# A change to a kernel

A Trainium2 kernel in Tile. Each change is traced through the code before it is run; then its result is given, and at the end why.

## The inputs

The reference program's inputs, by name, type and shape:

~~~text
L0_attn_x: float32 [4, 2048, 256]
L0_attn_w_qkv: float32 [768, 256]
L0_attn_w_out: float32 [256, 256]
L0_ffn_w_router: float32 [8, 256]
L0_ffn_w_gate: float32 [512, 256]
L0_ffn_w_down: float32 [8, 256, 512]
L0_c: float32 [4, 256]
L0_wmod: float32 [256, 1536]
~~~

## The kernel

This version passes the check below.

~~~python
import math
from contextlib import ExitStack
import concourse.bass as bass
import concourse.tile as tile
from concourse import mybir
from concourse.masks import make_block_diagonal, make_identity, make_upper_triangular
from concourse._compat import with_exitstack
F32 = mybir.dt.float32
AF = mybir.ActivationFunctionType
ALU = mybir.AluOpType
AX = mybir.AxisListType
P = 128
NB, L, D = 4, 2048, 256
DH = 16
NE = 8
HID = 512
N = NB * L
CAP = math.ceil(N / NE * 1.25)
G = 512
NT = G // P
GPB = L // G
NH = D // P
HPH = P // DH
NF = HID // P
LN_EPS = 1e-5
DEN_EPS = 1e-6
GATE_EPS = 1e-6
I32 = mybir.dt.int32
SLOTS = NE * CAP
O_GB, O_CW, O_TOK, W = D, 2 * D, 2 * D + NE, 2 * D + NE + 4
FAR = 65536.0
TPE = CAP // P
BLOCKS = [(i, min(4, TPE - i)) for i in range(0, TPE, 4)]
@with_exitstack
def adaln_block(ctx: ExitStack, tc, x, wqkvT, woutT, wrT, wgT, wdT, cT, wmod, out):
    nc = tc.nc
    PSUM = bass.MemoryType.PSUM
    const = ctx.enter_context(tc.tile_pool(name="const", bufs=1))
    ps = ctx.enter_context(tc.tile_pool(name="ps", bufs=2, space=PSUM))
    tokens = ctx.enter_context(ExitStack())
    xpool = tokens.enter_context(tc.tile_pool(name="xpool", bufs=4))
    def bank(name):
        return ps.tile([P, 512], F32, tag="bank", name=name)
    xg = x.rearrange("(g j p) d -> g p j d", p=P, j=NT)
    og = out.rearrange("(g j p) d -> g p j d", p=P, j=NT)
    xs = {}
    def load_x(g):
        xs[g] = xpool.tile([P, NT, D], F32, tag="x", name=f"x_{g}")
        nc.sync.dma_start(xs[g], xg[g])
    ident = const.tile([P, P], F32, name="ident")
    make_identity(nc, ident)
    tri = const.tile([P, P], F32, name="tri")
    make_upper_triangular(nc, tri, 1.0, diag=True)
    bd = const.tile([P, P], F32, name="bd")
    make_block_diagonal(nc, bd, DH)
    ones = const.tile([P, P], F32, name="ones")
    nc.gpsimd.memset(ones, 1.0)
    ones_g = const.tile([P, G], F32, name="ones_g")
    nc.gpsimd.memset(ones_g, 1.0)
    hsel = const.tile([P, HPH], F32, name="hsel")
    nc.gpsimd.memset(hsel, 1.0)
    nc.gpsimd.affine_select(
        out=hsel, in_=hsel, compare_op=ALU.is_ge, fill=0.0, base=0,
        pattern=[[-DH, HPH]], channel_multiplier=1,
    )
    nc.gpsimd.affine_select(
        out=hsel, in_=hsel, compare_op=ALU.is_ge, fill=0.0, base=DH - 1,
        pattern=[[DH, HPH]], channel_multiplier=-1,
    )
    par = const.tile([P, 2], F32, name="par")
    for q in range(2):
        nc.vector.tensor_reduce(par[:, q : q + 1], hsel[:, q::2], AX.X, ALU.add)
    tri8 = const.tile([P, NE, NE], F32, name="tri8")
    nc.gpsimd.memset(tri8, 1.0)
    nc.gpsimd.affine_select(
        out=tri8, in_=tri8, compare_op=ALU.is_gt, fill=0.0, base=0,
        pattern=[[1, NE], [-1, NE]], channel_multiplier=0,
    )
    hpick = const.tile([P, NH, 32], F32, name="hpick")
    nc.gpsimd.memset(hpick, 0.0)
    for h in range(NH):
        nc.gpsimd.tensor_copy(hpick[:, h, h * HPH : (h + 1) * HPH], hsel)
    spread = const.tile([P, NT, NH * HPH, DH], F32, name="spread")
    nc.gpsimd.memset(spread, 1.0)
    for j in range(NT):
        for s in (1, -1):
            nc.gpsimd.affine_select(
                out=spread[:, j], in_=spread[:, j], compare_op=ALU.is_ge, fill=0.0, base=-32 * j * s,
                pattern=[[-s, NH * HPH], [0, DH]], channel_multiplier=s,
            )
    mhalf = const.tile([P, NT], F32, name="mhalf")
    nc.gpsimd.memset(mhalf, -0.5)
    vpads = []
    for i in range(2):
        vp = const.tile([P, NT, D // 32, 3, DH], F32, name=f"vpad{i}")
        nc.vector.memset(vp, 0.0)
        vpads.append(vp)
    slots = tc.dram_tile([SLOTS, W], F32, name="slots")
    free = const.tile([P, W], F32, name="free")
    nc.gpsimd.memset(free, 0.0)
    nc.gpsimd.memset(free[:, O_TOK : O_TOK + 1], FAR)
    tok0 = const.tile([P, NT], F32, name="tok0")
    nc.gpsimd.iota(tok0, pattern=[[P, NT]], base=0, channel_multiplier=1, allow_small_or_imprecise_dtypes=True)
    eoff = const.tile([P, NE], F32, name="eoff")
    nc.gpsimd.iota(eoff, pattern=[[CAP, NE]], base=-1, channel_multiplier=0, allow_small_or_imprecise_dtypes=True)
    wqkv_sb = const.tile([P, NH, 3 * D], F32, name="wqkv_sb")
    wout_sb = const.tile([P, NH, D], F32, name="wout_sb")
    wr_sb = const.tile([P, NH, NE], F32, name="wr_sb")
    wg_sb = const.tile([P, NH, HID], F32, name="wg_sb")
    wr32 = const.tile([P, NH, 32], F32, name="wr32")
    nc.gpsimd.memset(wr32, 0.0)
    modc = const.tile([P, 4, NH, NB], F32, name="modc")
    gab = const.tile([P, NB, 2, D], F32, name="gab")
    scb = const.tile([P, NB, 2, D], F32, name="scb")
    with tc.tile_pool(name="setup", bufs=1) as sp:
        c_sb = sp.tile([P, NH, NB], F32, name="c_sb")
        wmod_sb = sp.tile([P, NH, 6 * D], F32, name="wmod_sb")
        nc.scalar.dma_start(c_sb, cT.rearrange("(k p) b -> p k b", p=P))
        nc.scalar.dma_start(wmod_sb, wmod.rearrange("(k p) m -> p k m", p=P))
        load_x(0)
        nc.scalar.dma_start(wqkv_sb, wqkvT.rearrange("(k p) m -> p k m", p=P))
        nc.scalar.dma_start(wout_sb, woutT.rearrange("(k p) m -> p k m", p=P))
        nc.scalar.dma_start(wr_sb, wrT.rearrange("(k p) m -> p k m", p=P))
        nc.scalar.dma_start(wg_sb, wgT.rearrange("(k p) m -> p k m", p=P))
        load_x(1)
        th = sp.tile([P, NH, NB], F32, name="th_c")
        nc.scalar.activation(th, c_sb, AF.Tanh, scale=0.5)
        sc = sp.tile([P, NH, NB], F32, name="sc")
        nc.vector.scalar_tensor_tensor(sc, th, 1.0, c_sb, ALU.add, ALU.mult)
        nc.vector.tensor_scalar(sc, sc, 0.5, None, ALU.mult)
        sc_rep = sp.tile([P, NH * NB, P], F32, name="sc_rep")
        nc.vector.tensor_copy(
            sc_rep, sc.rearrange("p k b -> p (k b)").unsqueeze(2).to_broadcast([P, NH * NB, P])
        )
        pc = bank("pc")
        for i, m in enumerate((0, 1, 3, 4)):
            for h in range(NH):
                o = (i * NH + h) * NB
                for k in range(NH):
                    nc.tensor.matmul(
                        pc[:, o : o + NB],
                        wmod_sb[:, k, m * D + h * P : m * D + (h + 1) * P],
                        sc[:, k, :],
                        start=(k == 0),
                        stop=(k == NH - 1),
                    )
        nc.vector.tensor_copy(modc.rearrange("p a h b -> p (a h b)"), pc[:, : 4 * NH * NB])
        nc.vector.tensor_scalar(modc[:, 1::2], modc[:, 1::2], 1.0, None, ALU.add)
        nc.gpsimd.tensor_copy(wr32[:, :, :NE], wr_sb)
        for b in range(NB):
            pg = bank(f"pg_{b}")
            for i, m in enumerate((2, 5)):
                for k in range(NH):
                    nc.tensor.matmul(
                        pg[:, i * D : (i + 1) * D],
                        sc_rep[:, k * NB + b, :],
                        wmod_sb[:, k, m * D : (m + 1) * D],
                        start=(k == 0),
                        stop=(k == NH - 1),
                    )
            sgn = sp.tile([P, 2 * D], F32, tag="sgn", name=f"sgn_{b}")
            nc.vector.tensor_scalar(sgn, pg, 0.0, 2.0, ALU.is_ge, ALU.mult)
            neg = sp.tile([P, 2 * D], F32, tag="neg", name=f"neg_{b}")
            nc.vector.tensor_scalar(neg, pg, -1.0, 0.25, ALU.mult, ALU.max)
            nc.vector.tensor_tensor(neg, neg, pg, ALU.max)
            nc.vector.scalar_tensor_tensor(
                gab[:, b].rearrange("p a d -> p (a d)"), sgn, -1.0, neg, ALU.add, ALU.mult
            )
            pg = bank(f"pg2_{b}")
            for i, m in enumerate((3, 4)):
                for k in range(NH):
                    nc.tensor.matmul(
                        pg[:, i * D : (i + 1) * D],
                        sc_rep[:, k * NB + b, :],
                        wmod_sb[:, k, m * D : (m + 1) * D],
                        start=(k == 0),
                        stop=(k == NH - 1),
                    )
            nc.vector.tensor_copy(scb[:, b, 0, :], pg[:, :D])
            nc.vector.tensor_scalar(scb[:, b, 1, :], pg[:, D:], 1.0, None, ALU.add)
    ps_sc = tokens.enter_context(tc.tile_pool(name="ps_sc", bufs=1, space=PSUM))
    ps_o = tokens.enter_context(tc.tile_pool(name="ps_o", bufs=1, space=PSUM))
    ps_st = tokens.enter_context(tc.tile_pool(name="ps_st", bufs=1, space=PSUM))
    w1 = tokens.enter_context(tc.tile_pool(name="w1", bufs=1))
    w2 = tokens.enter_context(tc.tile_pool(name="w2", bufs=2))
    w4 = tokens.enter_context(tc.tile_pool(name="w4", bufs=4))
    small = tokens.enter_context(tc.tile_pool(name="small", bufs=2))
    hrows = []
    for i in range(2):
        hr = w1.tile([P, NT, W], F32, name=f"hrow{i}")
        nc.gpsimd.memset(hr[:, :, O_TOK:], 0.0)
        hrows.append(hr)
    def after(later, earlier):
        for e in earlier:
            tc.add_manual_dep(
                later.ins, e.ins.name, mybir.DependencyInfo(mybir.DependencyClass.Sync, mybir.DependencyReason.DATA),
                reason="rows in DRAM",
            )
    def apart(inst, group, join=True):
        tc.declare_no_dep(inst.ins, group=group, query=mybir.DependencyQuery.ANY_SYNC, reason="different rows")
        if join:
            tc.add_to_no_dep_group(group, inst.ins)
    G_ = {}
    def stats(g, which, j, src):
        if j == 0:
            G_[f"st{which}"] = small.tile([P, NT, 6], F32, tag=f"st{which}", name=f"st{which}_{g}")
        nc.vector.bn_stats(G_[f"st{which}"][:, j, :], src[:, j, :])
    def spread_of(g, which):
        n = f"{which}_{g}"
        st = G_.pop(f"st{which}")
        mv = small.tile([P, NT, 2], F32, tag=f"mv{which}", name=f"mv{n}")
        for j in range(NT):
            nc.vector.bn_aggr(mv[:, j, :], st[:, j, :])
        ve = small.tile([P, NT], F32, tag=f"ve{which}", name=f"ve{n}")
        nc.vector.tensor_scalar(ve, mv[:, :, 1], LN_EPS, None, ALU.add)
        rstd = small.tile([P, NT], F32, tag=f"rstd{which}", name=f"rstd{n}")
        nc.gpsimd.tensor_tensor(rstd, ve, mhalf, ALU.pow)
        G_["mr", which] = mv, rstd
    def normalise(g, which, src):
        n = f"{which}_{g}"
        mv, rstd = G_.pop(("mr", which))
        nmr = small.tile([P, NT], F32, tag=f"nmr{which}", name=f"nmr{n}")
        nc.vector.scalar_tensor_tensor(nmr, mv[:, :, 0], -1.0, rstd, ALU.mult, ALU.mult)
        xn = w1.tile([P, NT, D], F32, tag=f"xn{which}", name=f"xn{n}")
        for j in range(NT):
            nc.scalar.activation(
                xn[:, j, :], src[:, j, :], AF.Identity, bias=nmr[:, j : j + 1], scale=rstd[:, j : j + 1]
            )
        G_[f"xn{which}", g] = xn
    def to_features(g, which, m):
        b = g // GPB
        xn = G_.pop((f"xn{which}", g))
        hT = w1.tile([P, NH, G], F32, tag=f"hT{which}", name=f"hT{which}_{g}")
        for h in range(NH):
            pt = bank(f"pt{which}_{g}_{h}")
            for j in range(NT):
                nc.tensor.transpose(pt[:, j * P : (j + 1) * P], xn[:, j, h * P : (h + 1) * P], ident)
            nc.scalar.activation(
                hT[:, h, :], pt, AF.Identity,
                bias=modc[:, m, h, b : b + 1], scale=modc[:, m + 1, h, b : b + 1],
            )
        G_[f"hT{which}", g] = hT
    def project(g, name, h, o, bufs):
        if h == 0:
            G_[name, g] = w2.tile([P, NH, G], F32, tag=name, name=f"{name}_{g}", bufs=bufs)
        hT, dst = G_["hTa", g], G_[name, g]
        pq = bank(f"p{name}_{g}_{h}")
        for k in range(NH):
            nc.tensor.matmul(
                pq, wqkv_sb[:, k, o + h * P : o + (h + 1) * P], hT[:, k, :], start=(k == 0), stop=(k == NH - 1)
            )
        ex = w2.tile([P, G], F32, tag="ex", name=f"ex{name}_{g}_{h}")
        nc.scalar.activation(ex, pq, AF.Exp)
        re = w2.tile([P, G], F32, tag="re", name=f"re{name}_{g}_{h}")
        nc.scalar.activation(re, pq, AF.Relu)
        nc.vector.scalar_tensor_tensor(dst[:, h, :], ex, 1.0, re, ALU.min, ALU.add)
    def values(g, j):
        hT, vp = G_["hTa", g], vpads[g % 2]
        pv = bank(f"pv_{g}_{j}")
        for i in range(2):
            for k in range(NH):
                nc.tensor.matmul(
                    pv[:, i * D : (i + 1) * D],
                    hT[:, k, (j + i) * P : (j + i + 1) * P],
                    wqkv_sb[:, k, 2 * D : 3 * D],
                    start=(k == 0),
                    stop=(k == NH - 1),
                )
        for i in range(2):
            nc.scalar.copy(
                vp[:, j + i, :, 0::2, :],
                pv[:, i * D : (i + 1) * D].rearrange("p (a q e) -> p a q e", q=2, e=DH),
            )
    def keys_by_token(g):
        kT = G_["k", g]
        kk = G_["kk", g] = w2.tile([P, NT, NH, P], F32, tag="kk", name=f"kk_{g}")
        for j in range(0, NT, 2):
            pk = bank(f"pk_{g}_{j}")
            for i in range(2):
                for h in range(NH):
                    nc.tensor.transpose(
                        pk[:, (i * NH + h) * P : (i * NH + h + 1) * P],
                        kT[:, h, (j + i) * P : (j + i + 1) * P],
                        ident,
                    )
            nc.scalar.copy(kk[:, j : j + 2].rearrange("p j h s -> p (j h s)"), pk)
    def running_keys(g):
        kT = G_["k", g]
        zc = w2.tile([P, NH, G], F32, tag="zc", name=f"zc_{g}")
        for h in range(NH):
            nc.vector.tensor_tensor_scan(
                zc[:, h, :], ones_g, kT[:, h, :],
                0.0 if g % GPB == 0 else G_["zc", g - 1][:, h, G - 1 : G],
                ALU.mult, ALU.add,
            )
        G_["zc", g] = zc
        G_.pop(("zc", g - 1), None)
    def times_keys(g, h):
        if h == 0:
            G_["zq", g] = w1.tile([P, NH, G], F32, tag="zq", name=f"zq_{g}")
        nc.gpsimd.tensor_tensor(G_["zq", g][:, h, :], G_["zc", g][:, h, :], G_["q", g][:, h, :], ALU.mult)
    def denominators(g):
        zq = G_.pop(("zq", g))
        pd = bank(f"pd_{g}")
        for h in range(NH):
            for j in range(NT):
                nc.tensor.matmul(
                    pd[32 * j : 32 * j + 32, :P], hpick[:, h, :], zq[:, h, j * P : (j + 1) * P],
                    start=(h == 0), stop=(h == NH - 1),
                )
        den = small.tile([P, P], F32, tag="den", name=f"den_{g}")
        nc.vector.tensor_scalar(den, pd[:, :P], DEN_EPS, None, ALU.max)
        rden = small.tile([P, P], F32, tag="rden", name=f"rden_{g}")
        nc.vector.reciprocal(rden, den)
        G_["rden", g] = rden
    def scaled_q(g):
        rden, qT = G_.pop(("rden", g)), G_.pop(("q", g))
        qs = w2.tile([P, NH, G], F32, tag="qs", name=f"qs_{g}")
        qeo = w2.tile([P, NH, 2, G], F32, tag="qeo", name=f"qeo_{g}")
        for h in range(NH):
            pr = bank(f"pr_{g}_{h}")
            for j in range(NT):
                nc.tensor.matmul(
                    pr[:, j * P : (j + 1) * P],
                    spread[:, j, h * HPH : (h + 1) * HPH, :].rearrange("p a e -> p (a e)"), rden,
                    start=True, stop=True,
                )
            nc.vector.tensor_tensor(qs[:, h, :], qT[:, h, :], pr, ALU.mult)
            for q in range(2):
                nc.scalar.activation(qeo[:, h, q, :], qs[:, h, :], AF.Copy, scale=par[:, q : q + 1])
        G_["qs", g], G_["qeo", g] = qs, qeo
    def scores(g, j):
        kT, qeo = G_["k", g], G_["qeo", g]
        cols = slice(j * P, (j + 1) * P)
        psc = ps_sc.tile([P, 4, NH, 2, P], F32, tag="psc", name=f"psc_{g}_{j}")
        for h in range(NH):
            for a in range(4):
                r = 32 * a
                nc.tensor.matmul(
                    psc[:, a, h], kT[r : r + 32, h, cols], qeo[r : r + 32, h, :, cols],
                    start=True, stop=True,
                )
        for m in range(2):
            at = w4.tile([P, 2 * NH * 2, P], F32, tag="at", name=f"at_{g}_{j}_{m}")
            masked = nc.vector.tensor_tensor(
                at,
                psc[:, 2 * m : 2 * m + 2].rearrange("p i h q t -> p (i h q) t"),
                tri.unsqueeze(1).to_broadcast([P, 2 * NH * 2, P]),
                ALU.mult,
            )
            G_["at", g, j, m] = at.rearrange("p (i h q) t -> p i h q t", i=2, h=NH)
        return masked
    def keep_state(g, j):
        if g % GPB == 0 and j == 0:
            G_["s_acc"] = w1.tile([P, NH, P], F32, tag="s_acc", name=f"s_acc_{g}")
        pst, vp, s_acc = ps_st.tile([P, 512], F32, tag="pst", name=f"pst_{g}_{j}"), vpads[g % 2], G_["s_acc"]
        for h in range(NH):
            nc.tensor.matmul(
                pst[:, h * P : (h + 1) * P], G_["kk", g][:, j, h, :], vp[:, j, h * 4 : h * 4 + 4, 0::2, :],
                start=True, stop=True,
            )
        flat = s_acc.rearrange("p h e -> p (h e)")
        if g % GPB == 0 and j == 0:
            nc.vector.tensor_copy(flat, pst[:, : NH * P])
        else:
            nc.vector.tensor_tensor(flat, flat, pst[:, : NH * P], ALU.add)
        s_msk = w2.tile([P, NH, P], F32, tag="s_msk", name=f"s_msk_{g}_{j}")
        nc.gpsimd.tensor_tensor(s_msk, s_acc, bd.unsqueeze(1).to_broadcast([P, NH, P]), ALU.mult)
        G_["s_new"] = s_msk
    def from_state(g, j):
        po = G_["po", g, j] = ps_o.tile([P, 512], F32, tag="po", name=f"po_{g}_{j}")
        if g % GPB == 0 and j == 0:
            return
        for h in range(NH):
            nc.tensor.matmul(
                po[:, h * P : (h + 1) * P], G_["s_old"][:, h, :], G_["qs", g][:, h, j * P : (j + 1) * P],
                start=(h == 0), stop=False,
            )
    def attend(g, j):
        po, vp = G_.pop(("po", g, j)), vpads[g % 2]
        att = [G_.pop(("at", g, j, m)) for m in range(2)]
        first = g % GPB == 0 and j == 0
        for h in range(NH):
            for q in range(2):
                for a in range(4):
                    nc.tensor.matmul(
                        po[32 * a : 32 * a + 32, h * P : (h + 1) * P],
                        vp[:, j, h * 4 + a, q : q + 2, :],
                        att[a // 2][:, a % 2, h, q, :],
                        start=(first and q == 0),
                        stop=(q == 1 and (first or h == NH - 1)),
                    )
        oT = w2.tile([P, NH, P], F32, tag="oT", name=f"oT_{g}_{j}")
        nc.scalar.copy(oT.rearrange("p h t -> p (h t)"), po[:, : NH * P])
        G_["oT", g, j] = oT
    def project_out(g, j):
        b = g // GPB
        if g % GPB == 0 and j == 0:
            wob = G_["wob"] = w1.tile([P, NH, D], F32, tag="wob", name=f"wob_{g}")
            for h in range(NH):
                nc.gpsimd.tensor_tensor(wob[:, h, :], wout_sb[:, h, :], gab[:, b, 0, :], ALU.mult)
        oT, xt = G_.pop(("oT", g, j)), xs[g]
        pw = bank(f"pw_{g}_{j}")
        for h in range(NH):
            nc.tensor.matmul(pw[:, :D], oT[:, h, :], G_["wob"][:, h, :], start=(h == 0), stop=(h == NH - 1))
        nc.vector.tensor_tensor(xt[:, j, :], xt[:, j, :], pw[:, :D], ALU.add)
        stats(g, "m", j, xt)
    to_slots, added = [], []
    def second_norm(g):
        b = g // GPB
        xt = xs[g]
        added.append(nc.sync.dma_start(og[g], xt))
        hr = hrows[g % 2]
        if g % GPB < 2:
            nc.gpsimd.tensor_copy(
                hr[:, :, O_GB : O_GB + D], gab[:, b, 1, :].unsqueeze(1).to_broadcast([P, NT, D])
            )
        nc.gpsimd.tensor_scalar(hr[:, :, O_TOK], tok0, float(g * G), None, ALU.add)
    def row_inputs(g, j):
        b = g // GPB
        h2 = hrows[g % 2][:, j, :D]
        nc.gpsimd.tensor_tensor(h2, G_["xm", g][:, j, :], scb[:, b, 1, :], ALU.mult)
        nc.gpsimd.tensor_tensor(h2, h2, scb[:, b, 0, :], ALU.add)
    def logits(g):
        hT = G_.pop(("hTm", g))
        pl = bank(f"pl_{g}")
        for k in range(NH):
            for j in range(NT):
                nc.tensor.matmul(
                    pl[32 * j : 32 * j + 32, :P], wr32[:, k, :], hT[:, k, j * P : (j + 1) * P],
                    start=(k == 0), stop=(k == NH - 1),
                )
        lgT = small.tile([P, P], F32, tag="lgT", name=f"lgT_{g}")
        nc.scalar.copy(lgT, pl[:, :P])
        G_["lgT", g] = lgT
    state = {}
    def ranks(g):
        lt = bank(f"lt_{g}")
        nc.tensor.transpose(lt[:, :P], G_.pop(("lgT", g)), ident)
        lg = lt[:, :P].rearrange("p (j e) -> p j e", j=NT)[:, :, :NE]
        def wide(t):
            return t.unsqueeze(2).to_broadcast([P, NT, NE])
        mx = small.tile([P, NT], F32, tag="mx", name=f"mx_{g}")
        nc.vector.tensor_reduce(mx, lg, AX.X, ALU.max)
        gt_ = small.tile([P, NT, NE], F32, tag="gates", name=f"gates_{g}")
        nc.vector.tensor_tensor(gt_, lg, wide(mx), ALU.subtract)
        nc.scalar.activation(gt_, gt_, AF.Exp)
        sm = small.tile([P, NT], F32, tag="sm", name=f"sm_{g}")
        nc.vector.tensor_reduce(sm, gt_, AX.X, ALU.add)
        nc.vector.reciprocal(sm, sm)
        nc.vector.tensor_tensor(gt_, gt_, wide(sm), ALU.mult)
        shape = [P, NT, NE, NE]
        other = gt_.unsqueeze(2).to_broadcast(shape)
        own = gt_.unsqueeze(3).to_broadcast(shape)
        ahead = small.tile(shape, F32, tag="ahead", name=f"ahead_{g}")
        nc.vector.tensor_tensor(ahead, other, own, ALU.is_gt)
        tie = small.tile(shape, F32, tag="tie", name=f"tie_{g}")
        nc.vector.tensor_tensor(tie, other, own, ALU.is_equal)
        nc.vector.tensor_tensor(tie, tie, tri8.unsqueeze(1).to_broadcast(shape), ALU.mult)
        nc.vector.tensor_tensor(ahead, ahead, tie, ALU.add)
        mask = small.tile([P, NT, NE], F32, tag="mask", name=f"mask_{g}")
        rank = small.tile([P, NT, NE], F32, tag="rank", name=f"rank_{g}")
        nc.vector.tensor_reduce(rank, ahead, AX.X, ALU.add)
        nc.vector.tensor_scalar(mask, rank, 1.5, None, ALU.is_lt)
        cnt = small.tile([P, NT + 1, NE], F32, tag="cnt", name=f"cnt_{g}")
        if g == 0:
            nc.gpsimd.memset(cnt[:, 0, :], 0.0)
        else:
            nc.gpsimd.tensor_copy(cnt[:, 0, :], state["cnt"][:, NT, :])
        for j in range(NT):
            nc.gpsimd.tensor_tensor(cnt[:, j + 1, :], cnt[:, j, :], mask[:, j, :], ALU.add)
        state["cnt"] = cnt
        G_["route", g] = gt_, mask, rank, cnt
    def dispatch(g):
        gt_, mask, rank, cnt = G_.pop(("route", g))
        hr = hrows[g % 2]
        def wide(t):
            return t.unsqueeze(2).to_broadcast([P, NT, NE])
        pp = bank(f"pp_{g}")
        nc.tensor.matmul(
            pp[:, : NT * NE], tri, mask.rearrange("p j e -> p (j e)"), start=True, stop=False
        )
        nc.tensor.matmul(
            pp[:, : NT * NE], ones, cnt[:, :NT, :].rearrange("p j e -> p (j e)"), start=False, stop=True
        )
        flat = gt_.rearrange("p j e -> p (j e)")
        slot = small.tile([P, NT, NE], F32, tag="slot", name=f"slot_{g}")
        sflat = slot.rearrange("p j e -> p (j e)")
        nc.vector.tensor_scalar(sflat, pp[:, : NT * NE], float(CAP) + 0.5, FAR, ALU.is_gt, ALU.mult)
        nc.vector.tensor_tensor(sflat, sflat, pp[:, : NT * NE], ALU.add)
        nc.vector.tensor_tensor(slot, slot, eoff.unsqueeze(1).to_broadcast([P, NT, NE]), ALU.add)
        keep = small.tile([P, NT, NE], F32, tag="keep", name=f"keep_{g}")
        kflat = keep.rearrange("p j e -> p (j e)")
        nc.vector.scalar_tensor_tensor(
            kflat, pp[:, : NT * NE], float(CAP) + 0.5, mask.rearrange("p j e -> p (j e)"), ALU.is_lt, ALU.mult
        )
        nc.vector.tensor_tensor(flat, flat, kflat, ALU.mult)
        s2 = small.tile([P, NT], F32, tag="s2", name=f"s2_{g}")
        nc.vector.tensor_reduce(s2, gt_, AX.X, ALU.add)
        nc.vector.tensor_scalar(s2, s2, GATE_EPS, None, ALU.add)
        nc.vector.reciprocal(s2, s2)
        nc.vector.scalar_tensor_tensor(
            hr[:, :, O_CW : O_CW + NE], gt_, 0.5, wide(s2), ALU.mult, ALU.mult
        )
        idx = small.tile([P, 2, NT], I32, tag="idx", name=f"idx_{g}")
        sel = small.tile([P, NT, NE], F32, tag="sel", name=f"sel_{g}")
        own_slot = small.tile([P, 2, NT], F32, tag="own_slot", name=f"own_slot_{g}")
        for c in range(2):
            nc.vector.scalar_tensor_tensor(sel, rank, float(c), slot, ALU.is_equal, ALU.mult)
            nc.vector.tensor_reduce(own_slot[:, c, :], sel, AX.X, ALU.add)
        nc.vector.tensor_copy(idx, own_slot)
        G_["idx", g] = idx
    def free_slots(i, then):
        for e in range(NE):
            at = e * CAP + i * P
            init = nc.sync.dma_start(slots[at : at + P, :], free)
            apart(init, "to_slots", join=False)
            after(init, [then])
    def send(g, j):
        idx, hr = G_["idx", g], hrows[g % 2]
        for c in range(2):
            row = nc.gpsimd.indirect_dma_start(
                out=slots[:, :],
                out_offset=bass.IndirectOffsetOnAxis(ap=idx[:, c, j : j + 1], axis=0),
                in_=hr[:, j, :],
                in_offset=None,
                bounds_check=SLOTS - 1,
                oob_is_err=False,
            )
            apart(row, "to_slots")
            to_slots.append(row)
    rows, wds = {}, {}
    def load_rows(e):
        wds[e] = e3.tile([P, NF, D], F32, tag="wd", name=f"wd_{e}", bufs=3)
        nc.scalar.dma_start(wds[e], wdT[:, e * D : (e + 1) * D].rearrange("(f p) d -> p f d", p=P))
        rows[e] = []
        for i, n in BLOCKS:
            r = e3.tile([P, 4, W], F32, tag="rows", name=f"rows_{e}_{i}")
            at = e * CAP + i * P
            load = nc.sync.dma_start(
                r[:, :n, :], slots[at : at + n * P, :].rearrange("(j p) w -> p j w", p=P)
            )
            after(load, to_slots)
            rows[e].append(r)
    def expert(e):
        xc = xcs[e % 2]
        toks = []
        for (i, n), r in zip(BLOCKS, rows[e]):
            tok = e6.tile([P, 4], I32, tag="tok", name=f"tok_{e}_{i}")
            nc.vector.tensor_copy(tok[:, :n], r[:, :n, O_TOK])
            toks.append(tok)
            for j in range(n):
                got = nc.gpsimd.indirect_dma_start(
                    out=xc[:, i + j, :],
                    out_offset=None,
                    in_=out[:, :],
                    in_offset=bass.IndirectOffsetOnAxis(ap=tok[:, j : j + 1], axis=0),
                    bounds_check=N - 1,
                    oob_is_err=False,
                )
                after(got, added)
        added.clear()
        for (i, n), r, tok in zip(BLOCKS, rows.pop(e), toks):
            m = n * P
            hT = e2.tile([P, NH, G], F32, tag="hT", name=f"hTe_{e}_{i}")
            for h in range(NH):
                pt = bank(f"pte_{e}_{i}_{h}")
                for j in range(n):
                    nc.tensor.transpose(pt[:, j * P : (j + 1) * P], r[:, j, h * P : (h + 1) * P], ident)
                nc.scalar.copy(hT[:, h, :m], pt[:, :m])
            hid = e2.tile([P, NF, G], F32, tag="hid", name=f"hid_{e}_{i}")
            for f in range(NF):
                ph = mbank(f"ph_{e}_{i}_{f}")
                for k in range(NH):
                    nc.tensor.matmul(
                        ph[:, :m],
                        wg_sb[:, k, f * P : (f + 1) * P],
                        hT[:, k, :m],
                        start=(k == 0),
                        stop=(k == NH - 1),
                    )
                th = e2.tile([P, G], F32, tag="th", name=f"th_{e}_{i}_{f}")
                nc.scalar.activation(th[:, :m], ph[:, :m], AF.Tanh, scale=0.5)
                nc.vector.scalar_tensor_tensor(hid[:, f, :m], th[:, :m], 1.0, ph[:, :m], ALU.add, ALU.mult)
            pe = ps_e.tile([P, 4, D], F32, tag="psc", name=f"pe_{e}_{i}")
            y = e2.tile([P, 4, D], F32, tag="y", name=f"y_{e}_{i}")
            for j in range(n):
                for f in range(NF):
                    nc.tensor.matmul(
                        pe[:, j, :],
                        hid[:, f, j * P : (j + 1) * P],
                        wds[e][:, f, :],
                        start=(f == 0),
                        stop=(f == NF - 1),
                    )
                nc.vector.scalar_tensor_tensor(
                    y[:, j, :], pe[:, j, :], r[:, j, O_CW + e : O_CW + e + 1], r[:, j, O_GB : O_GB + D],
                    ALU.mult, ALU.mult,
                )
                nc.vector.tensor_tensor(y[:, j, :], y[:, j, :], xc[:, i + j, :], ALU.add)
                put = nc.gpsimd.indirect_dma_start(
                    out=out[:, :],
                    out_offset=bass.IndirectOffsetOnAxis(ap=tok[:, j : j + 1], axis=0),
                    in_=y[:, j, :],
                    in_offset=None,
                    bounds_check=N - 1,
                    oob_is_err=False,
                )
                apart(put, f"expert_{e}")
                added.append(put)
    NG = N // G
    ET = mybir.EngineType
    with tc.manual_schedule(engines={ET.PE, ET.Activation, ET.DVE}):
        for g in range(2):
            for j in range(NT):
                stats(g, "a", j, xs[g])
            spread_of(g, "a")
            normalise(g, "a", xs[g])
            to_features(g, "a", 0)
            if g == 0:
                load_x(2)
                for h in range(NH):
                    project(0, "k", h, D, 2)
                running_keys(0)
                for h in range(NH):
                    project(0, "q", h, 0, 1)
                    times_keys(0, h)
                values(0, 0)
                values(0, 2)
                denominators(0)
                keys_by_token(0)
                scaled_q(0)
        last = None
        for s in range((NG + 2) * NT):
            g, j = divmod(s, NT)
            nxt = g + 1 if g + 1 < NG else None
            nrm = g + 2 if g + 2 < NG else None
            prv = g - 1 if 0 <= g - 1 < NG else None
            old = g - 2 if g >= 2 else None
            def done(last=last):
                if last is not None:
                    project_out(*last)
                    if last[1] == NT - 1:
                        second_norm(last[0])
            if g < NG:
                masked = scores(g, j)
                if 2 <= s < TPE + 2:
                    free_slots(s - 2, masked)
            if last is not None:
                attend(*last)
            if nxt is not None and j == 2:
                denominators(nxt)
            if prv is not None and j == 3:
                logits(prv)
            if g < NG and not (g % GPB == GPB - 1 and j == NT - 1):
                keep_state(g, j)
            if j == 0:
                if nxt is not None:
                    project(nxt, "k", 0, D, 2)
                done()
                if nxt is not None:
                    project(nxt, "k", 1, D, 2)
                    project(nxt, "q", 0, 0, 1)
                if prv is not None:
                    spread_of(prv, "m")
                if old is not None:
                    dispatch(old)
                if nxt is not None:
                    running_keys(nxt)
                    times_keys(nxt, 0)
            elif j == 1:
                if nxt is not None:
                    project(nxt, "q", 1, 0, 1)
                    times_keys(nxt, 1)
                if prv is not None:
                    normalise(prv, "m", xs[prv])
                    G_["xm", prv] = G_["xnm", prv]
                done()
                if nxt is not None:
                    values(nxt, 0)
                if nrm is not None:
                    for i in range(NT):
                        stats(nrm, "a", i, xs[nrm])
                    spread_of(nrm, "a")
                if g + 3 < NG:
                    load_x(g + 3)
            elif j == 2:
                if nxt is not None:
                    values(nxt, 2)
                done()
                if prv is not None:
                    to_features(prv, "m", 2)
                if nrm is not None:
                    normalise(nrm, "a", xs[nrm])
                if nxt is not None:
                    scaled_q(nxt)
            else:
                if nxt is not None:
                    keys_by_token(nxt)
                done()
                if nrm is not None:
                    to_features(nrm, "a", 0)
                if prv is not None:
                    ranks(prv)
                    xs.pop(prv)
            if old is not None:
                send(old, j)
            if prv is not None and j >= 1:
                for i in {1: (0,), 2: (1, 2), 3: (3,)}[j]:
                    row_inputs(prv, i)
            last = None
            if g < NG:
                from_state(g, j)
                G_["s_old"] = G_.get("s_new")
                last = (g, j)
    tokens.close()
    ps_m = ctx.enter_context(tc.tile_pool(name="ps_m", bufs=2, space=PSUM))
    ps_e = ctx.enter_context(tc.tile_pool(name="ps_e", bufs=2, space=PSUM))
    def mbank(name):
        return ps_m.tile([P, 512], F32, tag="mbank", name=name)
    e2 = ctx.enter_context(tc.tile_pool(name="e2", bufs=2))
    e3 = ctx.enter_context(tc.tile_pool(name="e3", bufs=5))
    e6 = ctx.enter_context(tc.tile_pool(name="e6", bufs=6))
    xcs = []
    for i in range(2):
        xc = e2.tile([P, TPE, D], F32, tag=f"xc{i}", name=f"xc{i}", bufs=1)
        nc.vector.memset(xc, 0.0)
        xcs.append(xc)
    load_rows(0)
    for e in range(NE):
        if e + 1 < NE:
            load_rows(e + 1)
        expert(e)
def kernel(L0_attn_x, L0_attn_w_qkv, L0_attn_w_out, L0_ffn_w_router, L0_ffn_w_gate, L0_ffn_w_down, L0_c, L0_wmod):
    import numpy as np
    import concourse.bacc as bacc
    from concourse.bass_utils import run_bass_kernel_spmd
    def arr(a):
        return np.ascontiguousarray(np.asarray(a))
    ins = {
        "x": arr(L0_attn_x).reshape(N, D),
        "wqkvT": arr(np.asarray(L0_attn_w_qkv).T),
        "woutT": arr(np.asarray(L0_attn_w_out).T),
        "wrT": arr(np.asarray(L0_ffn_w_router).T),
        "wgT": arr(np.asarray(L0_ffn_w_gate).T),
        "wdT": arr(np.asarray(L0_ffn_w_down).transpose(2, 0, 1)).reshape(HID, NE * D),
        "cT": arr(np.asarray(L0_c).T),
        "wmod": arr(L0_wmod),
    }
    nc = bacc.Bacc("TRN2", target_bir_lowering=False, num_devices=1)
    aps = [
        nc.dram_tensor(f"in_{name}_dram", a.shape, mybir.dt.from_np(a.dtype), kind="ExternalInput").ap()
        for name, a in ins.items()
    ]
    o = nc.dram_tensor("out_0_dram", (N, D), F32, kind="ExternalOutput").ap()
    with tile.TileContext(nc) as tc:
        adaln_block(tc, *aps, o)
    r = run_bass_kernel_spmd(nc, [{f"in_{n}_dram": a for n, a in ins.items()}], core_ids=[0])
    return r.results[0]["out_0_dram"].reshape(NB, L, D)
~~~

## The check

Each version is built for the chip and then run in the instruction-level simulator with its race detector on. The run must end, and the outputs must be finite and agree with the reference within bounds. A version can fail by a data race, a semaphore race, a deadlock, NaN or inf, wrong values, a read of memory that it has not written, or a refusal by the build. The simulator fills memory that was never written with NaN and refuses most reads of bytes that still belong to an earlier tile. Tile gives a tile its slot at its first write; tiles of one tag take their slots in the order in which the code first writes them, while other ready work may be reordered; a deadlock over slots is found when the kernel is built.

## Change 1, to the kernel above

~~~diff
--- before.py
+++ after.py
@@ -471,18 +471,23 @@
             nc.gpsimd.tensor_tensor(cnt[:, j + 1, :], cnt[:, j, :], mask[:, j, :], ALU.add)
         state["cnt"] = cnt
         G_["route", g] = gt_, mask, rank, cnt
-    def dispatch(g):
-        gt_, mask, rank, cnt = G_.pop(("route", g))
-        hr = hrows[g % 2]
-        def wide(t):
-            return t.unsqueeze(2).to_broadcast([P, NT, NE])
-        pp = bank(f"pp_{g}")
+    def positions(g):
+        gt_, mask, rank, cnt = G_["route", g]
+        pp = G_["pp"] = bank(f"pp_{g}")
         nc.tensor.matmul(
             pp[:, : NT * NE], tri, mask.rearrange("p j e -> p (j e)"), start=True, stop=False
         )
         nc.tensor.matmul(
             pp[:, : NT * NE], ones, cnt[:, :NT, :].rearrange("p j e -> p (j e)"), start=False, stop=True
         )
+        pos = small.tile([P, NT * NE], F32, tag="pos", name=f"pos_{g}")
+        nc.scalar.copy(pos, pp[:, : NT * NE])
+        G_["pos"] = pos
+    def dispatch(g):
+        gt_, mask, rank, cnt = G_.pop(("route", g))
+        hr, pp = hrows[g % 2], G_.pop("pos")
+        def wide(t):
+            return t.unsqueeze(2).to_broadcast([P, NT, NE])
         flat = gt_.rearrange("p j e -> p (j e)")
         slot = small.tile([P, NT, NE], F32, tag="slot", name=f"slot_{g}")
         sflat = slot.rearrange("p j e -> p (j e)")
@@ -610,17 +615,19 @@
                 added.append(put)
     NG = N // G
     ET = mybir.EngineType
-    with tc.manual_schedule(engines={ET.PE, ET.Activation, ET.DVE}):
-        for g in range(2):
+    with tc.manual_schedule(engines={ET.PE, ET.Activation, ET.DVE, ET.Pool}):
+        for g in range(3):
+            if g == 1:
+                load_x(2)
             for j in range(NT):
                 stats(g, "a", j, xs[g])
             spread_of(g, "a")
-            normalise(g, "a", xs[g])
-            to_features(g, "a", 0)
+            if g < 2:
+                normalise(g, "a", xs[g])
+                to_features(g, "a", 0)
+                for h in range(NH):
+                    project(g, "k", h, D, 2)
             if g == 0:
-                load_x(2)
-                for h in range(NH):
-                    project(0, "k", h, D, 2)
                 running_keys(0)
                 for h in range(NH):
                     project(0, "q", h, 0, 1)
@@ -655,58 +662,60 @@
             if g < NG and not (g % GPB == GPB - 1 and j == NT - 1):
                 keep_state(g, j)
             if j == 0:
+                if nrm is not None:
+                    normalise(nrm, "a", xs[nrm])
                 if nxt is not None:
-                    project(nxt, "k", 0, D, 2)
+                    project(nxt, "q", 0, 0, 1)
                 done()
                 if nxt is not None:
-                    project(nxt, "k", 1, D, 2)
-                    project(nxt, "q", 0, 0, 1)
+                    project(nxt, "q", 1, 0, 1)
+                    running_keys(nxt)
+                    for h in range(NH):
+                        times_keys(nxt, h)
                 if prv is not None:
                     spread_of(prv, "m")
                 if old is not None:
-                    dispatch(old)
-                if nxt is not None:
-                    running_keys(nxt)
-                    times_keys(nxt, 0)
+                    positions(old)
             elif j == 1:
                 if nxt is not None:
-                    project(nxt, "q", 1, 0, 1)
-                    times_keys(nxt, 1)
+                    keys_by_token(nxt)
+                done()
+                if nxt is not None:
+                    values(nxt, 0)
+                    values(nxt, 2)
                 if prv is not None:
                     normalise(prv, "m", xs[prv])
                     G_["xm", prv] = G_["xnm", prv]
-                done()
-                if nxt is not None:
-                    values(nxt, 0)
-                if nrm is not None:
-                    for i in range(NT):
-                        stats(nrm, "a", i, xs[nrm])
-                    spread_of(nrm, "a")
+                    xs.pop(prv)
                 if g + 3 < NG:
                     load_x(g + 3)
+                if old is not None:
+                    dispatch(old)
             elif j == 2:
-                if nxt is not None:
-                    values(nxt, 2)
+                if nrm is not None:
+                    to_features(nrm, "a", 0)
                 done()
                 if prv is not None:
                     to_features(prv, "m", 2)
-                if nrm is not None:
-                    normalise(nrm, "a", xs[nrm])
                 if nxt is not None:
                     scaled_q(nxt)
+                if g + 3 < NG:
+                    for i in range(NT):
+                        stats(g + 3, "a", i, xs[g + 3])
+                    spread_of(g + 3, "a")
             else:
-                if nxt is not None:
-                    keys_by_token(nxt)
+                if nrm is not None:
+                    project(nrm, "k", 0, D, 2)
                 done()
                 if nrm is not None:
-                    to_features(nrm, "a", 0)
+                    project(nrm, "k", 1, D, 2)
                 if prv is not None:
                     ranks(prv)
-                    xs.pop(prv)
-            if old is not None:
-                send(old, j)
+            if old is not None and j >= 1:
+                for i in {1: (0,), 2: (1, 2), 3: (3,)}[j]:
+                    send(old, i)
             if prv is not None and j >= 1:
-                for i in {1: (0,), 2: (1, 2), 3: (3,)}[j]:
+                for i in {1: (0,), 2: (1,), 3: (2, 3)}[j]:
                     row_inputs(prv, i)
             last = None
             if g < NG:
~~~

### Trace

1. Hunks in order.
 - `positions` is split from `dispatch`. The PSUM tile `pp` (tag "bank", 2 slots) is copied by ScalarE into a new SBUF tile `pos` (pool `small`, [P, 32], 2 slots), and `dispatch` reads `G_.pop("pos")` under the name `pp`.
 - `manual_schedule` gains `ET.Pool`. The prologue runs three groups, with `load_x(2)` at g == 1, k projections for groups 0 and 1, and stats only for group 2.
 - The loop body is rearranged. `normalise(nrm)` is at j=0, `to_features(nrm)` at j=2, k of `nrm` at j=3, both q halves and scan at j=0, `keys_by_token` and `values` at j=1, `dispatch` at j=1, and stats of g+3 at j=2.
 - `send` and `row_inputs` get new row schedules, and `xs.pop(prv)` moves to j=1.

2. Constants: N=8192, NG=16, GPB=4, CAP=1280, TPE=10. Steps s run 0..71, so g is 0..17.

3. Are the dictionary names for the "a" norm present when read?
 - Prologue groups 0 and 1 each set `("mr","a")` in `spread_of` and pop it in `normalise`. Group 2 sets it and leaves it.
 - At s=0, nrm=2 and `normalise(2)` pops it. At s=2, stats and `spread_of` of group 3 set it; s=4 pops it.
 - At g=12, j=2, group 15 is set; g=13, j=0 pops it. At g=13, `g + 3 < NG` is false, and g=14 has nrm None. The pairs match.
 - `xs[3]` comes from `load_x(3)` at s=1, before stats at s=2.

4. Are the "m" names still good? At j=0, `done()` runs `project_out(g-1, 3)`, then `spread_of(prv, "m")` pops `stm`. At j=1, `done()` now comes before `normalise(prv, "m")`; it makes a new `stm` for group g but does not touch `("mr","m")`. `G_["xm", prv]` is set at j=1, before the first `row_inputs` at the end of that step.

5. x slots, four of them. At g=0, j=1, x_0..x_3 fill them. At g=1, j=1, x_4 needs the slot of x_0. Its last readers are `second_norm(0)`'s output DMA at s=4 and `normalise(0, "m")` at s=5, both written before `load_x(4)`. `xs.pop(prv)` comes after them, and nothing later indexes `xs[prv]`: `row_inputs` reads `G_["xm", g]`. At g=16, prv=15 is popped after `done()` already ran at j=0.

6. k slots, two. Does k_{g+2}, now written a group earlier, overwrite a live k_g?
 - k_0 and k_1 are made in the prologue. k_2 is first written at s=3 in `project(nrm, "k", 0, D, 2)`.
 - k_0's last reader is `scores(0, 3)`, emitted at the top of s=3; its scan and transposes are in the prologue. At a middle trip, g=7, k_9 replaces k_7 after `scores(7, 3)`. The last is k_15 at s=55.
 - PE has the score matmuls earlier in its fixed order, so the DVE write waits on work already queued. This closes without a cycle.

7. `hTa` has one slot. hTa_2 is first written at s=2. hTa_1 is read by k in the prologue, q at s=0, and both `values(1, ...)` at s=1. `values(nxt, 2)` would have collided at j=2 after `to_features`, but it was moved to j=1. hTa_2 is then read by k at s=3, q at s=4 and values at s=5. Likewise `xna` is written at j=0 and read at j=2, before the next j=0.

8. q, zq, zc, kk. q has one slot: q_0 ends in `scaled_q(0)` in the prologue; q_1 begins at s=0 and ends at s=2. zq_1 is written by Pool at s=0 and read by `denominators(1)` at s=2. `running_keys(nxt)` needs k_nxt, complete by the previous j=3 (prologue for nxt=1), and zc_{g}, still in the dictionary. kk_{g+1} at j=1 takes the slot of kk_{g-1}, whose last reader `keep_state(g-1, 3)` or earlier is in the previous group.

9. `vpads`: `values(nxt)` writes the pad of group g-1. `attend(g-1, 3)` runs at j=0; the writes come at j=1. In that same step `attend(g, 0)` reads the other pad.

10. `positions` and `pos`. `G_["route", g]` is set by `ranks` at j=3 of group g+1, read at j=0 of group g+2, and popped by `dispatch` at j=1. ScalarE writes `pos` completely, 32 columns, before DVE reads `pp[:, : NT * NE]`. SBUF inputs to those VectorE instructions are legal and start at partition 0, like `mask` and `sflat`, so the two-input quadrant warning is not met. The bank is released after the copy; the leftover `G_["pp"]` reference is never read. Growth is about 256 bytes per partition. The one-position-per-tag order holds: old runs 0..15, ending at g=17.

11. Small tiles: `ranks(g-1)` at j=3 needs the slots of group g-3, whose dispatch was in group g-1. Group g-2's gates and rank end at `dispatch` in j=1 of group g. `cnt` of g-2 is still readable when Pool copies its last row at j=3.

12. Does fixed Pool order make a cycle? Pool's loop work (s_msk, zq, rstd, wob, second_norm copies, cnt, sends, row_inputs) is issued in code order. Each waits on work earlier in code: on PE, ScalarE or DVE, which have the same code order, on Pool itself, or on DMAs. With group 4: wob_4 at s=17 comes after s_msk of that step; its old readers were at s=16. For every tag checked, the old tile's last reader precedes the new first write. `at` holds four live tiles in four slots, `po` one in one, since `attend(last)` precedes `from_state`. "bank" tiles are each evacuated in the function that makes them. No edge points forward in code.

13. `send` and the rows. Dispatch(old) is at j=1 and the first send is after it in the same step, so `idx` and `O_CW` exist. Sends cover rows 0; 1,2; 3: all four, each once. `row_inputs` covers 0; 1; 2,3: all four. `second_norm(g)`, the next writer of `hrows[g % 2]`, runs at j=0 of group g+1, after the last send of g-2 at j=3. Those SWDGE reads are tracked, so the Pool write waits for their completion, not for queue order.

14. Slot initialisation against sends. `free_slots` runs at s=2..11 with i=0..9. The first send moves from s=8 to s=9, later. At s=9..11 group 0 can occupy at most 512 positions per expert, i below 4, already emitted at s=2..5. The inits exempted by `apart(init, ..., join=False)` after s=9 are i=8, 9, rows from 1024 up. Group 1 sends start at s=13, after all inits. The rows are disjoint.

15. Space estimate: constants near 52 KiB, x 16, w1 near 40, w2 near 64, at 16, small near 10, about 198 KiB against the roughly 208 KiB that the Trainium skill's SBUF page gives as usable. No pool but `small` grew, and the added 256 bytes are far from the margin. PSUM bank counts are unchanged.

16. Weighing. No fault is found. The riskiest new access is the early write of k_{g+2} at j=3, closed by `masked = scores(g, j)` at the top of the same step; next is hTa at j=2, closed by `values(nxt, 2)` at j=1. The remaining doubt is how the builder treats a manually ordered Pool queue with indirect DMAs, which the printed lines do not show. The forecast is a pass.

Verdict before the run: it passes the check (chance of passing: 88 in 100).

### Result

The version passed the check.

## Why change 1 passed

A near version deadlocked:

~~~text
DeadlockException: Deadlock detected!
Tile x_4_970 (needed by I-971, InstDMACopy from kernel.py::49) is waiting for a slot of tag 'x' of pool 'xpool' (bufs=4); all of that tag's slots are held by x_0_140, x_1_146, x_2_407, x_3_604.
Tile hTa_2_584 (needed by I-590, InstActivation from kernel.py::238) is waiting for a slot of tag 'hTa' of pool 'w1' (bufs=1); all of that tag's slots are held by hTa_1_430.
Tile pv_1_0_597 (needed by I-598, InstMatmult from kernel.py::262) is waiting for a slot of tag 'bank' of pool 'ps' (bufs=2); all of that tag's slots are held by pta_2_0_585, pta_2_1_591.
[cut]
~~~

From that version to this one:

~~~diff
--- before.py
+++ after.py
@@ -681,8 +681,7 @@
                     keys_by_token(nxt)
                 done()
-                if nrm is not None:
-                    to_features(nrm, "a", 0)
                 if nxt is not None:
                     values(nxt, 0)
+                    values(nxt, 2)
                 if prv is not None:
                     normalise(prv, "m", xs[prv])
@@ -694,6 +693,6 @@
                     dispatch(old)
             elif j == 2:
-                if nxt is not None:
-                    values(nxt, 2)
+                if nrm is not None:
+                    to_features(nrm, "a", 0)
                 done()
                 if prv is not None:
~~~

The place most easily broken is `hTa`: tag `f"hT{which}"` sits in `w1`, which has `bufs=1`. `hTa_2` can therefore be first written only after the last read of `hTa_1`. Those reads are the k projections in the prologue, q at s=0, and `values(1, 0)` and `values(1, 2)`, now both at s=1. `to_features(nrm, "a", 0)` comes at s=2, so the wait points backward in code.

The near version called `to_features(nrm, "a", 0)` at s=1 before `values(nxt, 0)`, and left `values(nxt, 2)` to s=2. Its message prints the loop. `hTa_2_584`, needed by the activation I-590, waits for the slot of `hTa_1_430`. The matmul I-598 is among the reads that must finish first, but it needs a `bank` slot. Both slots are held by `pta_2_0_585` and `pta_2_1_591`, which the blocked activations must evacuate. The `x_4_970` wait is likely a consequence.

The rule comes from the code's slot counts and the message: in a fixed engine order, a one-slot tile's last reader should come before its successor's first write; a reader placed after it deadlocks if it needs something the blocked write holds up, here the two `bank` slots. The near version shows the deadlock at the build, and the passing run shows the repaired order clear in the build and the simulator. A run on the chip: not run.

The trace in hindsight. The forecast was right. Step 7 decided it: it listed every reader of `hTa_1` and named `values(nxt, 2)` as the call that had to move ahead of `to_features`. Steps 6 and 12 close the other slot risks: k_2 is written at s=3 after `scores(0, 3)`, and four `at` tiles fit four slots. Recounted, k_15 at s=55, the sends of group 0 from s=9 and of group 1 from s=13, and the estimate near 198 KiB all hold. Step 16 left open how the builder treats a manually ordered Pool queue with indirect DMAs. The pass settles that for this order in the build and the simulator, not on the chip.

To carry over. When a software pipeline under a manual engine order moves a stage earlier, list every reader of each one-slot tile that the stage rewrites, and check that all of them come before the rewrite. Check also that the rewrite does not hold the PSUM slots those readers need.
